# A change to a kernel

A Trainium2 kernel in raw Bass. Each change is traced through the code before it is run; then its result is given, and at the end why.

## The inputs

From the reference program:

~~~python
kernel_name = 'mk_cond_resid_d2_seqx_r4_0dcb30'
~~~

The reference program's inputs, by name, type and shape:

~~~text
x: float32 [2, 1024, 256]
cond_1024: float32 [2, 256]
L0_cond_Wx: float32 [256, 1024]
L0_cond_Wh: float32 [256, 1024]
L0_cond_b: float32 [1024]
L1_cond_weight: float32 [256, 256]
~~~

## The kernel

This version passes the check below.

~~~python
import concourse.bass as bass
from concourse import mybir
from contextlib import ExitStack
P = 128
EPS = 1e-8
F32 = mybir.dt.float32
ACT = mybir.ActivationFunctionType
ALU = mybir.AluOpType
def build(nc, xT_in, condT_in, Wx, Wh, bT, bC, w, outT):
    D, B, SEQ = xT_in.shape
    K = D // P
    G = 4
    Q = P // G
    I_, F_, O_, G_ = range(G)
    PAIR = 2
    TURNED = (I_, G_)
    STILL = (F_, O_)
    T = 4
    ROWS = T * B
    NBODY = SEQ // T
    CELL = 8
    AT_I, AT_F, AT_G, AT_HALF, AT_C = 0, 1, 2, 4, 5
    WARM = 32
    AT_X = 256
    NOUT = 512
    NCH = SEQ // NOUT
    ctx = ExitStack()
    with ctx:
        def sb(name, shape):
            return ctx.enter_context(nc.sbuf_tensor(name, shape, F32))
        def sem(name):
            return ctx.enter_context(nc.semaphore(name))
        wx_sb = sb("wx_sb", [P, K, G * D])
        wh_sb = sb("wh_sb", [P, K, G * D])
        bias_sb = sb("bias_sb", [P, PAIR * D])
        bias_col = sb("bias_col", [P, PAIR * K])
        picks = sb("picks", [P, Q])
        xh = sb("xh", [P, K, B, SEQ + 2 * T])
        xp = sb("xp", [P, K, ROWS])
        hst = sb("hst", [P, K, T * ROWS])
        gates = sb("gates", [P, K, B, CELL])
        junk = sb("junk", [P, K, B, G])
        ogate = sb("ogate", [P, K, B])
        zeros = sb("zeros", [P, P])
        tanhc = sb("tanhc", [P, K, B])
        warmed = sb("warmed", [P, 1])
        condT = sb("condT", [P, K, B])
        ysq = sb("ysq", [P, K, B])
        yscale = sb("yscale", [P, K, B])
        w_sb = sb("w_sb", [P, K, D])
        wsq = sb("wsq", [P, K, D])
        demod = sb("demod", [P, K, B])
        wmod = sb("wmod", [P, B, K, D])
        ores = sb("ores", [P, 2, NOUT])
        pA = [ctx.enter_context(nc.psum_tensor(f"pA{j}", [P, 512], F32)) for j in range(K)]
        pB = ctx.enter_context(nc.psum_tensor("pB", [P, K, PAIR, 512], F32))
        pS = ctx.enter_context(nc.psum_tensor("pS", [P, K, 512], F32))
        pT = [pB[:, j, 0, :] for j in range(K)]
        sums = [pB[:, j, 1, :] for j in range(K)] + [pS[:, j, :] for j in range(K)]
        pD, pX, pO = pS[:, 0, :], pT[0][:, AT_X:AT_X + PAIR * K * ROWS], pA
        x_begun, x_loaded, cond_loaded, w_loaded, wx_loaded, wh_loaded, bias_loaded = (sem(n) for n in (
            "x_begun", "x_loaded", "cond_loaded", "w_loaded", "wx_loaded", "wh_loaded", "bias_loaded"))
        out_written = [sem(f"out_written{n}") for n in range(2)]
        bias_zeroed, buffers_zeroed, operands_ready = (sem(n) for n in (
            "bias_zeroed", "buffers_zeroed", "operands_ready"))
        ys_ready, squares_ready, demod_summed, demod_added, demod_rooted, demod_ready, wmod_ready = (sem(n) for n in (
            "ys_ready", "squares_ready", "demod_summed", "demod_added", "demod_rooted", "demod_ready", "wmod_ready"))
        picks_zeroed, xp_ready, x_summed, zeros_ready, filled, xh_ready, layer_summed, result_ready = (sem(n) for n in (
            "picks_zeroed", "xp_ready", "x_summed", "zeros_ready", "filled", "xh_ready", "layer_summed", "result_ready"))
        sums_ready = [sem(f"sums_ready{j}") for j in range(K)]
        osum_ready = [sem(f"osum_ready{j}") for j in range(K)]
        turned_and_fsum_ready = [sem(f"turned_and_fsum_ready{j}") for j in range(K)]
        gates_ready = [sem(f"gates_ready{j}") for j in range(K)]
        x_edged = sem("x_edged")
        x_carried = [sem(f"x_carried{n}") for n in range(PAIR)]
        cell_ready = [sem(f"cell_ready{j}") for j in range(K)]
        tanh_ready = [sem(f"tanh_ready{j}") for j in range(K)]
        h_ready = [sem(f"h_ready{j}") for j in range(K)]
        block = ctx.enter_context(nc.Block())
        XCUT = [0, 64, 384, 704, SEQ]
        UNITS = [(b, ch, o) for ch in range(NCH) for b in range(B) for o in range(K)]
        def two(of, c, j, step):
            return of.rearrange("p (g d) -> p g d", d=D)[:, ::step, j * P + c * Q:j * P + (c + 1) * Q]
        def tile(of, c, j, g):
            lo = g * D + j * P + c * Q
            return of[:, lo:lo + Q]
        def h_slot(t):
            return (ROWS + B) * t
        @block.sync
        def _(sp):
            sp.dma_start(wx_sb[:, :, :], Wx.rearrange("(k p) g -> p k g", p=P)).then_inc(wx_loaded, 16)
            for k in range(K):
                sp.dma_start(xh[:, k, :, 1:1 + XCUT[1]], xT_in[k * P:(k + 1) * P, :, 0:XCUT[1]]).then_inc(x_begun, 16)
            sp.wait_ge(h_ready[0], 2 * T)
            for lo, hi in zip(XCUT[1:], XCUT[2:]):
                for k in range(K):
                    sp.dma_start(xh[:, k, :, 1 + lo:1 + hi], xT_in[k * P:(k + 1) * P, :, lo:hi]).then_inc(x_loaded, 16)
            sp.dma_start(w_sb[:, :, :], w.rearrange("(k p) o -> p k o", p=P)).then_inc(w_loaded, 16)
            for n, (b, ch, o) in enumerate(UNITS):
                sp.wait_ge(result_ready, n + 1)
                sp.dma_start(outT[o * P:(o + 1) * P, b, ch * NOUT:(ch + 1) * NOUT], ores[:, n % 2, :]).then_inc(out_written[n % 2], 16)
            for n in range(2):
                sp.wait_ge(out_written[n], 16 * (len(UNITS) // 2))
        @block.gpsimd
        def _(pool):
            pool.memset(bias_sb[:, :], 0.0).then_inc(bias_zeroed, 1)
            pool.memset(xh[:, :, :, 0:1], 0.0).then_inc(x_edged, 1)
            pool.memset(xh[:, :, :, 1 + SEQ:SEQ + 2 * T], 0.0).then_inc(xh_ready, T)
            def spread(t):
                pool.tensor_copy(xp[:, :, :].rearrange("p k (t b) -> p k b t", b=B), xh[:, :, :, t]).then_inc(xp_ready, 1)
            pool.wait_ge(x_edged, 1)
            pool.wait_ge(x_begun, 16 * K)
            spread(slice(0, T))
            pool.wait_ge(filled, 1)
            spread(slice(T, 2 * T))
            def bodies(lo, hi, aside=None):
                with pool.Fori(lo, hi) as it:
                    for s in range(T):
                        for j in range(K):
                            pool.wait_ge(h_ready[j], it * T + (s + 2))
                        at = h_slot((s + 2) % T)
                        now = xh[:, :, :, bass.ds(it * T + (s + 1), 1)]
                        pool.tensor_tensor(now, now, hst[:, :, at:at + B].unsqueeze(3), ALU.add).then_inc(xh_ready, 1)
                    pool.wait_ge(filled, it + 2)
                    spread(bass.ds(it * T + 2 * T, T))
                    if aside is not None:
                        aside()
            def squares(k):
                pool.tensor_tensor(wsq[:, k, :], w_sb[:, k, :], w_sb[:, k, :], ALU.mult).then_inc(squares_ready, 1)
            def modulated(b, k):
                pool.tensor_tensor(wmod[:, b, k, :], w_sb[:, k, :], yscale[:, k, b:b + 1].broadcast_to([P, D]),
                                   ALU.mult).then_inc(wmod_ready, 1)
            EARLY = XCUT[1] // T - 3
            bodies(0, EARLY)
            pool.wait_ge(x_loaded, 16 * K * (len(XCUT) - 2))
            pool.wait_ge(w_loaded, 16)
            pool.wait_ge(ys_ready, 1)
            for k in range(K):
                bodies(EARLY + k, EARLY + k + 1, lambda: squares(k))
            for n in range(B * K):
                bodies(EARLY + K + n, EARLY + K + n + 1, lambda: modulated(n // K, n % K))
            bodies(EARLY + K + B * K, NBODY)
        @block.scalar
        def _(act):
            act.dma_start(wh_sb[:, :, :], Wh.rearrange("(k p) g -> p k g", p=P)).then_inc(wh_loaded, 16)
            act.dma_start(condT[:, :, :], condT_in.rearrange("p (k b) -> p k b", k=K)).then_inc(cond_loaded, 16)
            act.wait_ge(bias_zeroed, 1)
            for n, g in enumerate(TURNED):
                act.dma_start(bias_sb[0:1, n * D:(n + 1) * D], bT[:, g * D:(g + 1) * D]).then_inc(bias_loaded, 16)
            act.dma_start(bias_col[:, :], bC[:, F_ * K:(O_ + 1) * K]).then_inc(bias_loaded, 16)
            act.wait_ge(zeros_ready, 1)
            act.activation(warmed[:, :], zeros[:, 0:1], ACT.Sigmoid)
            with act.Fori(0, NBODY) as it:
                for s in range(T):
                    t = (s + 1) % T
                    cols = slice(B * t, B * (t + 1))
                    for j in range(K):
                        act.wait_ge(turned_and_fsum_ready[j], it * (2 * T) + 2 * (s + 1))
                        act.activation(gates[:, j, :, 0:2 * PAIR].rearrange("p b (q a) -> p a q b", a=PAIR),
                                       pB[:, j, :, 0:PAIR * Q].rearrange("p a (q r) -> p a q r", q=PAIR)[:, :, :, cols],
                                       ACT.Sigmoid).then_inc(gates_ready[j], 1)
                    for j in range(K):
                        act.wait_ge(osum_ready[j], it * T + (s + 1))
                        act.activation(ogate[:, j, :], sums[K + j][:, cols], ACT.Sigmoid)
                        act.wait_ge(cell_ready[j], it * T + (s + 1))
                        act.activation(tanhc[:, j, :], gates[:, j, :, AT_C], ACT.Tanh, scale=2.0).then_inc(tanh_ready[j], 1)
            act.wait_ge(demod_added, 1)
            act.activation(demod[:, :, :], demod[:, :, :], ACT.Sqrt).then_inc(demod_rooted, 1)
        @block.tensor
        def _(pe):
            def fill_bias(j):
                for c in range(G):
                    last = pe.matmul(pA[j][c * Q:(c + 1) * Q, 0:PAIR * Q].rearrange("p (g u) -> p g u", u=Q), picks[:, :],
                                     two(bias_sb[:, :], c, j, 1), start=True, stop=False, skip_group_check=True)
                return last
            def fill_x(j, k):
                for c in range(G):
                    last = pe.matmul(pA[j][c * Q:c * Q + ROWS, 0:PAIR * Q].rearrange("p (g u) -> p g u", u=Q), xp[:, k, :],
                                     two(wx_sb[:, k, :], c, j, G_), start=False, stop=False, skip_group_check=True)
                return last
            def sum_x(n, k):
                for c in range(G):
                    last = pe.matmul(pX[c * Q:(c + 1) * Q, n * ROWS:(n + 1) * ROWS], tile(wx_sb[:, k, :], c, n % K, STILL[n // K]),
                                     xp[:, k, :], start=(k == 0), stop=(k == K - 1), skip_group_check=True)
                return last
            XSUMS = [(n, k) for n in range(PAIR * K) for k in range(K)]
            def turned(t, j, k):
                lo, M = ROWS * t, B * (t + 1)
                for c in range(G):
                    last = pe.matmul(pA[j][c * Q:c * Q + M, 0:PAIR * Q].rearrange("p (g u) -> p g u", u=Q), hst[:, k, lo:lo + M],
                                     two(wh_sb[:, k, :], c, j, G_), start=False, stop=True, skip_group_check=True)
                return last
            def turned_one(t, j, k, n):
                lo, M = ROWS * t, B * (t + 1)
                for c in range(G):
                    last = pe.matmul(pA[j][c * Q:c * Q + M, n * Q:(n + 1) * Q], hst[:, k, lo:lo + M],
                                     tile(wh_sb[:, k, :], c, j, TURNED[n]), start=False, stop=True, skip_group_check=True)
                return last
            def still(t, g, j, k, cs=range(G)):
                n = STILL.index(g) * K + j
                for c in cs:
                    last = pe.matmul(sums[n][c * Q:(c + 1) * Q, B * t:B * (t + 1)], tile(wh_sb[:, k, :], c, j, g),
                                     hst[:, k, h_slot(t):h_slot(t) + B], start=False, stop=True, skip_group_check=True)
                return last
            def filler(start):
                pe.matmul(pA[0][0:Q, P:2 * P], picks[:, :], zeros[:, :], start=start, stop=True, skip_group_check=True)
            pe.wait_ge(zeros_ready, 1)
            pe.wait_ge(operands_ready, 1)
            for n in range(PAIR * K):
                for c in range(G):
                    pe.matmul(sums[n][c * Q:(c + 1) * Q, 0:PAIR * Q], picks[:, :], zeros[:, 0:PAIR * Q], start=True, stop=True)
            for _ in range(WARM):
                filler(True)
            pe.wait_ge(operands_ready, 3)
            for j in range(K):
                fill_bias(j)
            pe.wait_ge(xp_ready, 1)
            for n, k in XSUMS:
                last = sum_x(n, k)
            last.then_inc(x_summed, 1)
            for j in range(K):
                for k in range(K):
                    last = fill_x(j, k)
            last.then_inc(filled, 1)
            pe.wait_ge(operands_ready, 4)
            for n in range(PAIR):
                pe.wait_ge(x_carried[n], 1)
            with pe.Fori(0, NBODY) as it:
                for s in range(T):
                    t = (s + 1) % T
                    pe.wait_ge(h_ready[0], it * T + (s + 1))
                    turned(t, 0, 0)
                    turned_one(t, 1, 0, 0)
                    pe.wait_ge(h_ready[1], it * T + (s + 1))
                    turned(t, 0, 1).then_inc(sums_ready[0], 1)
                    turned_one(t, 1, 0, 1)
                    turned(t, 1, 1).then_inc(sums_ready[1], 1)
                    if t == 0:
                        pe.wait_ge(x_carried[0], it + 2)
                    for j in range(K):
                        still(t, F_, j, 0)
                        still(t, F_, j, 1).then_inc(turned_and_fsum_ready[j], 1)
                    if t == 0:
                        pe.wait_ge(x_carried[1], it + 2)
                    for j in range(K):
                        still(t, O_, j, 0)
                        still(t, O_, j, 1).then_inc(osum_ready[j], 1)
                    if s < PAIR:
                        if s == 0:
                            pe.wait_ge(xp_ready, it + 2)
                        pe.wait_ge(gates_ready[0], it * T + (s + 1))
                        for n, k in XSUMS[s * len(XSUMS) // PAIR:(s + 1) * len(XSUMS) // PAIR]:
                            last = sum_x(n, k)
                        if s == PAIR - 1:
                            last.then_inc(x_summed, 1)
                    elif t == T - 1:
                        pe.wait_ge(gates_ready[1], it * T + (s + 1))
                        for j in range(K):
                            fill_bias(j)
                        for j in range(K):
                            for k in range(K):
                                last = fill_x(j, k)
                        last.then_inc(filled, 1)
                    else:
                        pe.wait_ge(xh_ready, it * T + (2 * T - 1))
                        pe.wait_ge(gates_ready[0], it * T + (s + 1))
                        filler(False)
            pe.wait_ge(squares_ready, K)
            pe.wait_ge(x_carried[1], NBODY + 1)
            pe.wait_ge(h_ready[0], SEQ + 1)
            for o in range(K):
                for k in range(K):
                    last = pe.matmul(pD[:, o * B:(o + 1) * B], wsq[:, k, o * P:(o + 1) * P], ysq[:, k, :],
                                     start=(k == 0), stop=(k == K - 1))
            last.then_inc(demod_summed, 1)
            pe.wait_ge(wmod_ready, B * K)
            pe.wait_ge(xh_ready, T + SEQ)
            for n, (b, ch, o) in enumerate(UNITS):
                if n >= 2:
                    pe.wait_ge(result_ready, n - 1)
                for k in range(K):
                    last = pe.matmul(pO[n % 2][:, :], wmod[:, b, k, o * P:(o + 1) * P],
                                     xh[:, k, b, 1 + ch * NOUT:1 + (ch + 1) * NOUT], start=(k == 0), stop=(k == K - 1))
                last.then_inc(layer_summed, 1)
        @block.vector
        def _(dve):
            dve.memset(picks[:, :], 0.0).then_inc(picks_zeroed, 1)
            dve.memset(zeros[:, :], 0.0).then_inc(zeros_ready, 1)
            dve.wait_ge(picks_zeroed, 1)
            dve.memset(picks[0:1, 0:ROWS], 1.0).then_inc(operands_ready, 1)
            dve.memset(gates[:, :, :, :], 0.0).then_inc(buffers_zeroed, 1)
            dve.memset(hst[:, :, :], 0.0).then_inc(buffers_zeroed, 1)
            dve.wait_ge(buffers_zeroed, 2)
            dve.memset(gates[:, :, :, AT_HALF:AT_HALF + 1], -0.5)
            dve.wait_ge(cond_loaded, 16)
            dve.tensor_scalar(yscale[:, :, :], condT[:, :, :], 1.0 / D ** 0.5, None, ALU.mult).then_inc(ys_ready, 1)
            dve.wait_ge(ys_ready, 1)
            dve.tensor_tensor(ysq[:, :, :], yscale[:, :, :], yscale[:, :, :], ALU.mult)
            g_cols = slice(G_ * D, (G_ + 1) * D)
            dve.wait_ge(bias_loaded, 16 * 3)
            dve.tensor_scalar(bias_sb[0:1, D:PAIR * D], bias_sb[0:1, D:PAIR * D], 2.0, None, ALU.mult).then_inc(operands_ready, 1)
            dve.wait_ge(wx_loaded, 16)
            dve.tensor_scalar(wx_sb[:, :, g_cols], wx_sb[:, :, g_cols], 2.0, None, ALU.mult).then_inc(operands_ready, 1)
            dve.wait_ge(wh_loaded, 16)
            dve.tensor_scalar(wh_sb[:, :, g_cols], wh_sb[:, :, g_cols], 2.0, None, ALU.mult).then_inc(operands_ready, 1)
            for j in range(K):
                dve.tensor_copy(hst[:, j, h_slot(1):h_slot(1) + B], condT[:, j, :]).then_inc(h_ready[j], 1)
            def carry_x(n):
                at = n * K * ROWS
                into = pS if n else pB[:, :, 1, :]
                dve.tensor_tensor(into[:, :, 0:ROWS], pX[:, at:at + K * ROWS].rearrange("p (j r) -> p j r", r=ROWS),
                                  bias_col[:, n * K:(n + 1) * K].unsqueeze(2).broadcast_to([P, K, ROWS]),
                                  ALU.add).then_inc(x_carried[n], 1)
            dve.wait_ge(x_summed, 1)
            for n in range(PAIR):
                carry_x(n)
            with dve.Fori(0, NBODY) as it:
                for s in range(T):
                    t = (s + 1) % T
                    for j in range(K):
                        dve.wait_ge(sums_ready[j], it * T + (s + 1))
                        dve.transpose(pT[j][:, 0:PAIR * Q], pA[j][:, 0:PAIR * Q]).then_inc(turned_and_fsum_ready[j], 1)
                    for j in range(K):
                        dve.wait_ge(gates_ready[j], it * T + (s + 1))
                        for b in range(B):
                            cell = dve.tensor_tensor_reduce(
                                out=junk[:, j, b, :], in0=gates[:, j, b, AT_I:AT_F + 1].unsqueeze(2).broadcast_to([P, 2, 2]),
                                in1=gates[:, j, b, AT_G:AT_G + 6].rearrange("p (a c) -> p a c", a=2)[:, :, ::2],
                                scale=1.0, scalar=0.0, op0=ALU.mult, op1=ALU.add,
                                accum_out=gates[:, j, b, AT_C:AT_C + 1])
                        cell.then_inc(cell_ready[j], 1)
                    if t == T - 1:
                        dve.wait_ge(x_summed, it + 2)
                        carry_x(0)
                    at = h_slot((t + 1) % T)
                    for j in range(K):
                        dve.wait_ge(tanh_ready[j], it * T + (s + 1))
                        dve.tensor_tensor(hst[:, j, at:at + B], tanhc[:, j, :], ogate[:, j, :], ALU.mult).then_inc(h_ready[j], 1)
                    if t == T - 1:
                        carry_x(1)
            dve.wait_ge(demod_summed, 1)
            dve.tensor_scalar(demod[:, :, :], pD[:, 0:K * B].rearrange("p (o b) -> p o b", o=K), EPS, None,
                              ALU.add).then_inc(demod_added, 1)
            dve.wait_ge(demod_rooted, 1)
            dve.reciprocal(demod[:, :, :], demod[:, :, :]).then_inc(demod_ready, 1)
            dve.wait_ge(demod_ready, 1)
            for n, (b, ch, o) in enumerate(UNITS):
                dve.wait_ge(layer_summed, n + 1)
                if n >= 2:
                    dve.wait_ge(out_written[n % 2], 16 * (n // 2))
                dve.scalar_tensor_tensor(out=ores[:, n % 2, :], in0=pO[n % 2][:, :], scalar=demod[:, o, b:b + 1],
                                         in1=xh[:, o, b, 1 + ch * NOUT:1 + (ch + 1) * NOUT], op0=ALU.mult,
                                         op1=ALU.add).then_inc(result_ready, 1)
def kernel(**inputs):
    import numpy as _np
    import concourse.bacc as _bacc
    from concourse import mybir as _mybir
    from concourse.bass_utils import run_bass_kernel_spmd as _run
    x = _np.asarray(inputs["x"])
    b, seq, d = x.shape
    laid = {
        "xT": _np.ascontiguousarray(x.transpose(2, 0, 1)),
        "condT": _np.ascontiguousarray(_np.asarray(inputs["cond_1024"]).T.reshape(d // 128, 128, b).transpose(1, 0, 2).reshape(128, -1)),
        "Wx": _np.ascontiguousarray(inputs["L0_cond_Wx"]),
        "Wh": _np.ascontiguousarray(inputs["L0_cond_Wh"]),
        "bT": _np.ascontiguousarray(_np.asarray(inputs["L0_cond_b"]).reshape(1, 4 * d)),
        "bC": _np.ascontiguousarray(_np.asarray(inputs["L0_cond_b"]).reshape(4 * d // 128, 128).T),
        "w": _np.ascontiguousarray(inputs["L1_cond_weight"]),
    }
    nc = _bacc.Bacc("TRN2", target_bir_lowering=False, num_devices=1)
    arrays, args = {}, []
    for name, a in laid.items():
        arrays[f"in_{name}_dram"] = a
        args.append(nc.dram_tensor(f"in_{name}_dram", a.shape, _mybir.dt.from_np(a.dtype), kind="ExternalInput").ap())
    args.append(nc.dram_tensor("outT_dram", (d, b, seq), _mybir.dt.float32, kind="ExternalOutput").ap())
    build(nc, *args)
    r = _run(nc, [arrays], core_ids=[0])
    return _np.ascontiguousarray(r.results[0]["outT_dram"].transpose(1, 2, 0))
~~~

## The check

Each version is built for the chip and then run in the instruction-level simulator with its race detector on. The run must end, and the outputs must be finite and agree with the reference within bounds. A version can fail by a data race, a semaphore race, a deadlock, NaN or inf, wrong values, a read of memory that it has not written, or a refusal by the build. The simulator fills memory that was never written with NaN and refuses most reads of bytes that still belong to an earlier tile.

## Change 1, to the kernel above

~~~diff
--- before.py
+++ after.py
@@ -6,7 +6,7 @@
 F32 = mybir.dt.float32
 ACT = mybir.ActivationFunctionType
 ALU = mybir.AluOpType
-def build(nc, xT_in, condT_in, Wx, Wh, bT, bC, w, outT):
+def build(nc, xT_in, condT_in, Wx, Wh, bR, bC, w, outT):
     D, B, SEQ = xT_in.shape
     K = D // P
     G = 4
@@ -21,6 +21,7 @@
     CELL = 8
     AT_I, AT_F, AT_G, AT_HALF, AT_C = 0, 1, 2, 4, 5
     WARM = 32
+    FILL = (1, 1, 1, 2)
     AT_X = 256
     NOUT = 512
     NCH = SEQ // NOUT
@@ -32,7 +33,7 @@
             return ctx.enter_context(nc.semaphore(name))
         wx_sb = sb("wx_sb", [P, K, G * D])
         wh_sb = sb("wh_sb", [P, K, G * D])
-        bias_sb = sb("bias_sb", [P, PAIR * D])
+        bias_rows = sb("bias_rows", [P, K, PAIR * Q])
         bias_col = sb("bias_col", [P, PAIR * K])
         picks = sb("picks", [P, Q])
         xh = sb("xh", [P, K, B, SEQ + 2 * T])
@@ -52,17 +53,17 @@
         demod = sb("demod", [P, K, B])
         wmod = sb("wmod", [P, B, K, D])
         ores = sb("ores", [P, 2, NOUT])
-        pA = [ctx.enter_context(nc.psum_tensor(f"pA{j}", [P, 512], F32)) for j in range(K)]
+        pAA = ctx.enter_context(nc.psum_tensor("pA", [P, K, 512], F32))
         pB = ctx.enter_context(nc.psum_tensor("pB", [P, K, PAIR, 512], F32))
         pS = ctx.enter_context(nc.psum_tensor("pS", [P, K, 512], F32))
+        pA = [pAA[:, j, :] for j in range(K)]
         pT = [pB[:, j, 0, :] for j in range(K)]
         sums = [pB[:, j, 1, :] for j in range(K)] + [pS[:, j, :] for j in range(K)]
         pD, pX, pO = pS[:, 0, :], pT[0][:, AT_X:AT_X + PAIR * K * ROWS], pA
         x_begun, x_loaded, cond_loaded, w_loaded, wx_loaded, wh_loaded, bias_loaded = (sem(n) for n in (
             "x_begun", "x_loaded", "cond_loaded", "w_loaded", "wx_loaded", "wh_loaded", "bias_loaded"))
         out_written = [sem(f"out_written{n}") for n in range(2)]
-        bias_zeroed, buffers_zeroed, operands_ready = (sem(n) for n in (
-            "bias_zeroed", "buffers_zeroed", "operands_ready"))
+        buffers_zeroed, operands_ready = (sem(n) for n in ("buffers_zeroed", "operands_ready"))
         ys_ready, squares_ready, demod_summed, demod_added, demod_rooted, demod_ready, wmod_ready = (sem(n) for n in (
             "ys_ready", "squares_ready", "demod_summed", "demod_added", "demod_rooted", "demod_ready", "wmod_ready"))
         picks_zeroed, xp_ready, x_summed, zeros_ready, filled, xh_ready, layer_summed, result_ready = (sem(n) for n in (
@@ -71,7 +72,8 @@
         osum_ready = [sem(f"osum_ready{j}") for j in range(K)]
         turned_and_fsum_ready = [sem(f"turned_and_fsum_ready{j}") for j in range(K)]
         gates_ready = [sem(f"gates_ready{j}") for j in range(K)]
-        x_edged = sem("x_edged")
+        x_edged, rows_doubled, rows_cleared, rows_reset = (sem(n) for n in (
+            "x_edged", "rows_doubled", "rows_cleared", "rows_reset"))
         x_carried = [sem(f"x_carried{n}") for n in range(PAIR)]
         cell_ready = [sem(f"cell_ready{j}") for j in range(K)]
         tanh_ready = [sem(f"tanh_ready{j}") for j in range(K)]
@@ -103,7 +105,6 @@
                 sp.wait_ge(out_written[n], 16 * (len(UNITS) // 2))
         @block.gpsimd
         def _(pool):
-            pool.memset(bias_sb[:, :], 0.0).then_inc(bias_zeroed, 1)
             pool.memset(xh[:, :, :, 0:1], 0.0).then_inc(x_edged, 1)
             pool.memset(xh[:, :, :, 1 + SEQ:SEQ + 2 * T], 0.0).then_inc(xh_ready, T)
             def spread(t):
@@ -144,9 +145,7 @@
         def _(act):
             act.dma_start(wh_sb[:, :, :], Wh.rearrange("(k p) g -> p k g", p=P)).then_inc(wh_loaded, 16)
             act.dma_start(condT[:, :, :], condT_in.rearrange("p (k b) -> p k b", k=K)).then_inc(cond_loaded, 16)
-            act.wait_ge(bias_zeroed, 1)
-            for n, g in enumerate(TURNED):
-                act.dma_start(bias_sb[0:1, n * D:(n + 1) * D], bT[:, g * D:(g + 1) * D]).then_inc(bias_loaded, 16)
+            act.dma_start(bias_rows[:, :, :], bR).then_inc(bias_loaded, 16)
             act.dma_start(bias_col[:, :], bC[:, F_ * K:(O_ + 1) * K]).then_inc(bias_loaded, 16)
             act.wait_ge(zeros_ready, 1)
             act.activation(warmed[:, :], zeros[:, 0:1], ACT.Sigmoid)
@@ -168,11 +167,6 @@
             act.activation(demod[:, :, :], demod[:, :, :], ACT.Sqrt).then_inc(demod_rooted, 1)
         @block.tensor
         def _(pe):
-            def fill_bias(j):
-                for c in range(G):
-                    last = pe.matmul(pA[j][c * Q:(c + 1) * Q, 0:PAIR * Q].rearrange("p (g u) -> p g u", u=Q), picks[:, :],
-                                     two(bias_sb[:, :], c, j, 1), start=True, stop=False, skip_group_check=True)
-                return last
             def fill_x(j, k):
                 for c in range(G):
                     last = pe.matmul(pA[j][c * Q:c * Q + ROWS, 0:PAIR * Q].rearrange("p (g u) -> p g u", u=Q), xp[:, k, :],
@@ -202,27 +196,32 @@
                     last = pe.matmul(sums[n][c * Q:(c + 1) * Q, B * t:B * (t + 1)], tile(wh_sb[:, k, :], c, j, g),
                                      hst[:, k, h_slot(t):h_slot(t) + B], start=False, stop=True, skip_group_check=True)
                 return last
-            def filler(start):
-                pe.matmul(pA[0][0:Q, P:2 * P], picks[:, :], zeros[:, :], start=start, stop=True, skip_group_check=True)
+            def clear(of):
+                for c in range(G):
+                    pe.matmul(of[c * Q:(c + 1) * Q, 0:PAIR * Q], picks[:, :], zeros[:, 0:PAIR * Q], start=True, stop=True)
+            def filler(count):
+                for _ in range(count):
+                    pe.matmul(pA[0][0:Q, P:2 * P], picks[:, :], zeros[:, :], start=False, stop=True, skip_group_check=True)
             pe.wait_ge(zeros_ready, 1)
             pe.wait_ge(operands_ready, 1)
             for n in range(PAIR * K):
-                for c in range(G):
-                    pe.matmul(sums[n][c * Q:(c + 1) * Q, 0:PAIR * Q], picks[:, :], zeros[:, 0:PAIR * Q], start=True, stop=True)
-            for _ in range(WARM):
-                filler(True)
-            pe.wait_ge(operands_ready, 3)
+                clear(sums[n])
             for j in range(K):
-                fill_bias(j)
+                last = clear(pA[j])
+            filler(WARM)
+            pe.matmul(pA[K - 1][0:Q, P:2 * P], picks[:, :], zeros[:, :], start=False, stop=True,
+                      skip_group_check=True).then_inc(rows_cleared, 1)
+            pe.wait_ge(operands_ready, 2)
             pe.wait_ge(xp_ready, 1)
             for n, k in XSUMS:
                 last = sum_x(n, k)
             last.then_inc(x_summed, 1)
+            pe.wait_ge(rows_reset, 1)
             for j in range(K):
                 for k in range(K):
                     last = fill_x(j, k)
             last.then_inc(filled, 1)
-            pe.wait_ge(operands_ready, 4)
+            pe.wait_ge(operands_ready, 3)
             for n in range(PAIR):
                 pe.wait_ge(x_carried[n], 1)
             with pe.Fori(0, NBODY) as it:
@@ -253,18 +252,18 @@
                             last = sum_x(n, k)
                         if s == PAIR - 1:
                             last.then_inc(x_summed, 1)
+                        filler(FILL[s])
                     elif t == T - 1:
-                        pe.wait_ge(gates_ready[1], it * T + (s + 1))
-                        for j in range(K):
-                            fill_bias(j)
+                        pe.wait_ge(rows_reset, it + 2)
                         for j in range(K):
                             for k in range(K):
                                 last = fill_x(j, k)
                         last.then_inc(filled, 1)
+                        filler(FILL[s])
                     else:
                         pe.wait_ge(xh_ready, it * T + (2 * T - 1))
                         pe.wait_ge(gates_ready[0], it * T + (s + 1))
-                        filler(False)
+                        filler(FILL[s])
             pe.wait_ge(squares_ready, K)
             pe.wait_ge(x_carried[1], NBODY + 1)
             pe.wait_ge(h_ready[0], SEQ + 1)
@@ -297,8 +296,13 @@
             dve.wait_ge(ys_ready, 1)
             dve.tensor_tensor(ysq[:, :, :], yscale[:, :, :], yscale[:, :, :], ALU.mult)
             g_cols = slice(G_ * D, (G_ + 1) * D)
-            dve.wait_ge(bias_loaded, 16 * 3)
-            dve.tensor_scalar(bias_sb[0:1, D:PAIR * D], bias_sb[0:1, D:PAIR * D], 2.0, None, ALU.mult).then_inc(operands_ready, 1)
+            def reset_rows():
+                dve.tensor_copy(pAA[:, :, 0:PAIR * Q], bias_rows[:, :, :]).then_inc(rows_reset, 1)
+            dve.wait_ge(bias_loaded, 16 * 2)
+            dve.tensor_scalar(bias_rows[:, :, Q:PAIR * Q], bias_rows[:, :, Q:PAIR * Q], 2.0, None, ALU.mult).then_inc(rows_doubled, 1)
+            dve.wait_ge(rows_doubled, 1)
+            dve.wait_ge(rows_cleared, 1)
+            reset_rows()
             dve.wait_ge(wx_loaded, 16)
             dve.tensor_scalar(wx_sb[:, :, g_cols], wx_sb[:, :, g_cols], 2.0, None, ALU.mult).then_inc(operands_ready, 1)
             dve.wait_ge(wh_loaded, 16)
@@ -320,6 +324,9 @@
                     for j in range(K):
                         dve.wait_ge(sums_ready[j], it * T + (s + 1))
                         dve.transpose(pT[j][:, 0:PAIR * Q], pA[j][:, 0:PAIR * Q]).then_inc(turned_and_fsum_ready[j], 1)
+                    if t == T - 1:
+                        dve.wait_ge(turned_and_fsum_ready[1], it * (2 * T) + (2 * s + 1))
+                        reset_rows()
                     for j in range(K):
                         dve.wait_ge(gates_ready[j], it * T + (s + 1))
                         for b in range(B):
@@ -363,7 +370,7 @@
         "condT": _np.ascontiguousarray(_np.asarray(inputs["cond_1024"]).T.reshape(d // 128, 128, b).transpose(1, 0, 2).reshape(128, -1)),
         "Wx": _np.ascontiguousarray(inputs["L0_cond_Wx"]),
         "Wh": _np.ascontiguousarray(inputs["L0_cond_Wh"]),
-        "bT": _np.ascontiguousarray(_np.asarray(inputs["L0_cond_b"]).reshape(1, 4 * d)),
+        "bR": _np.ascontiguousarray(_np.repeat(_np.asarray(inputs["L0_cond_b"]).reshape(4, d // 128, 4, 32)[0::3].transpose(2, 1, 0, 3), 32, axis=0).reshape(128, d // 128, 64)),
         "bC": _np.ascontiguousarray(_np.asarray(inputs["L0_cond_b"]).reshape(4 * d // 128, 128).T),
         "w": _np.ascontiguousarray(inputs["L1_cond_weight"]),
     }
~~~

### Trace

1. Hunks in order.
   - `build` takes `bR` in place of `bT`, in the same position as the key in `laid`. `FILL` is added.
   - `bias_sb` becomes `bias_rows` [P, K, 64].
   - The two `pA` banks become one tensor `pAA` [P, K, 512] with per-`j` views.
   - `bias_zeroed` and its Pool memset go. `rows_doubled`, `rows_cleared` and `rows_reset` are added.
   - ACT loads `bR` with one DMA, so `bias_loaded` reaches 32.
   - PE loses `fill_bias` and gains `clear` and `filler(count)`. Its `operands_ready` waits are renumbered to 2 and 3.
   - The body waits `rows_reset` in place of `gates_ready[1]` before `fill_x`, and fillers follow each step.
   - DVE gains `reset_rows`, once before the loop and once per body at t == T-1, behind a wait on `turned_and_fsum_ready[1]`.
   - The host builds `bR`.

2. Layout of `bR`. The bias reshapes to (4, K, 4, 32), and `[0::3]` keeps gates 0 and 3. The transpose gives (c, K, g, u), and `repeat` makes partition 32c+r hold block c. Column `g*32+u` of slice j is thus bias 3*g*D + j*128 + c*32 + u. That equals what `two(bias_sb, c, j, 1)` selected with quadrant c. The G half `Q:PAIR*Q` is doubled on DVE. Rows from ROWS up to 31 now hold the bias where they held 0. ACT reads only transposed columns `B*t:B*(t+1)`, all below ROWS, so those values are finite and unread.

3. Counts. `operands_ready` gets picks (1), wx (2) and wh (3), all from DVE, and PE waits for 1, 2 and 3. `bias_loaded` is 2 DMAs × 16 = 32, and the wait is `16 * 2`, the full total, so no partial completion passes. `rows_doubled` orders the in-place doubling before the copy that reads it.

4. Do the written bits let `fill_x` add to bytes that DVE wrote? The Trainium skill on PSUM says VectorE writes leave the bits alone and a matmul without `first_mm` adds where the bit is set. `clear(pA[j])` uses `start=True` on all four quadrants, columns 0:64, which sets those bits. The fillers use `start=False` on columns 128:256 and clear nothing. No later `start=True` touches `pA` until `pO`. The bias seed therefore survives. `clear` returns None, so `last = clear(pA[j])` is None, but `last` is reassigned by `sum_x` before any `then_inc`.

5. Prologue collision. `rows_cleared` rides on the last PE matmul into the two `pA` banks, and matmuls complete in order. DVE waits for 1 and then copies into both banks. PE meanwhile writes `pX`, which is in `pB`. PE then waits `rows_reset` 1 before `fill_x`. This is ordered. The 4-byte copy of [P, K, 64] into PSUM is legal for VectorE.

6. Body fillers on bank `pA[0]`. At s=0, 1 and 3 they follow `gates_ready[0]`, which follows the transpose of `pA[0]`. At s=2 they follow `rows_reset`. The next transpose waits `sums_ready[0]` from later PE work. No bank overlap appears.

7. `rows_reset` trips: 1 before the loop, then one per body at s=2. PE waits `it + 2`: 2 at it=0, 12 at it=10, and NBODY+1 at the last trip. Each is met by one engine only. Dropping `gates_ready[1]` leaves the `pA` transposes to be covered by `rows_reset`, which rides on a later DVE copy; the reset itself must be ordered after them too.

8. That order rests on `dve.wait_ge(turned_and_fsum_ready[1], it * (2 * T) + (2 * s + 1))`. Who increments this semaphore? DVE does, with `dve.transpose(pT[j]..., pA[j]...).then_inc(turned_and_fsum_ready[j], 1)`. PE does too, with `still(t, F_, j, 1).then_inc(turned_and_fsum_ready[j], 1)`. That is two per step. At it=0, s=2 the value before the step is 4. ACT waited for 4 in s=1 and the h chain made both engines follow it, so 4 is solid. The step then adds one from DVE and one from PE, giving 6.

9. The new wait is for 5. ACT's wait in the same step is for 6, which needs both increments, so their order does not matter there. For 5, either alone is enough. Are the two ordered? DVE's transpose of `pA[1]` waits for `sums_ready[1]`, incremented by PE's `turned(t, 1, 1)`. PE then goes on: at s=2, t=3, so no `x_carried` wait stands in front of the F sums, and nothing holds `still(t, F_, 1, 1)` behind the transpose. They are concurrent. At it=10 the base is 84 and the wait is for 85, with the same choice. The last body repeats it.

10. Could the wait's purpose still be served? If PE's increment arrives first, 5 is met while the transpose of `pA[1]` may still be reading, and `reset_rows()` overwrites `pAA[:, :, 0:64]`. Only the position of both on the DVE queue would then separate them. The Trainium skill on VectorE says the DRAIN does not make a same-engine read-after-write safe. For a write after a read it states no guarantee. In timing, PE has 16 small F matmuls before its increment against two 64-column transposes, so the transpose probably comes first. That is likelihood, not an edge. The wait can be met by different increments.

11. Other places.
    - `pX`, `pS` and `pB` ordering is unchanged: PE writes only `pA` after the s=2 O sums.
    - `carry_x(0)` waits for `x_summed`.
    - No cycle exists: the wait for 5 is always reached, and PE's `rows_reset` wait needs only DVE work that waits on earlier PE work.
    - `xp` reuse still hangs on `filled`.
    - At the end, `pO` starts after `h_ready[0]` reaches SEQ+1, past every reset.

12. Weighing. Values, bits, layout and liveness hold. The fault is the odd threshold on a semaphore with two unordered incrementers, present in body 0 and every body after. A checker of semaphore ordering should report it as a wait that either PE's or DVE's increment can satisfy. A data race on `pA[1]` is the lesser reading, and a pass remains possible if the detector credits DVE's own order. The forecast is a semaphore race.

Verdict before the run: it fails with a semaphore race (chance of passing: 30 in 100).

### Result

The version failed with a semaphore race.

~~~text
SemaphoreRace: DVE (I-946) waits for semaphore $131 turned_and_fsum_ready1 >= 5, which can be met by PE (I-736) (incremented it to 5) and also by DVE (I-940) (incremented it to 6): on hardware the wait may pass after either.
~~~

## Trying a fix

Steps 8 and 9 found it: DVE's I-946 waits for 5 on turned_and_fsum_ready1, which PE's I-736 or DVE's own I-940 can meet. The repair must count both increments of the step, so the transpose is always included; ACT already waits that way, for 6.

~~~diff
--- before.py
+++ after.py
@@ -326,5 +326,5 @@
                         dve.transpose(pT[j][:, 0:PAIR * Q], pA[j][:, 0:PAIR * Q]).then_inc(turned_and_fsum_ready[j], 1)
                     if t == T - 1:
-                        dve.wait_ge(turned_and_fsum_ready[1], it * (2 * T) + (2 * s + 1))
+                        dve.wait_ge(turned_and_fsum_ready[1], it * (2 * T) + 2 * (s + 1))
                         reset_rows()
                     for j in range(K):
~~~

At s=2 the threshold becomes 6, then 14, exactly the total after PE's and DVE's increments. The next step's increments follow h_ready, which DVE raises after this wait, so none can stand in. PE issues its F sums before it waits for rows_reset, so no cycle forms. The remaining risk is a race on pA[0], whose transpose is covered only through the later transpose on DVE's in-order queue, or a seed value fault that the first message hid. Chance of passing: 88 in 100.

The patched version passed the check.

The pass confirms that 6 on index 1 ends the ambiguity, and neither risk in the forecast showed; it proves nothing for a chip, where the patched version was not run. This is a cure. It gives up a small overlap: `reset_rows()` now also waits for PE's F sums of that step, which write other banks. The seed by DVE stays, and the check reports no other wait.

## Why change 1 failed

The deciding rule, which the message states, is that a wait must not be satisfiable by either of two unordered increments. Before the change, PE's `fill_bias` overwrote the banks behind `gates_ready[1]`, which ACT raises only after its own wait has counted both increments of the step.

Chip harm is unclear. The copy follows the transpose on one DVE queue. The Trainium skill's VectorE page says that the next op waits for the pipe to empty, but that one which is not held starts earlier.

The trace in hindsight. Steps 8 and 9 decided it. Step 10 said "the transpose probably comes first"; in the run PE's increment came first. The patched version still seeds the banks with DVE writes, with the same `clear` and `bR`, so its pass bears out steps 2 and 4 in the simulator. The lesser reading in step 12, a race on `pA[1]`, was not reported.

To carry over. When a new wait is put on a semaphore that two engines increment in the same step, look for an order between the two increments, or between the wait and the one it does not count. Where there is none and both add the same amount, a threshold on that semaphore must need both increments, because an intermediate value does not say which of them happened.
